# A change to a kernel

A Trainium2 kernel in raw Bass. Each change is traced through the code before it is run; then its result is given, and at the end why.

## The inputs

From the reference program:

~~~python
kernel_name = 'mk_cond_resid_d4_seqx_r4_8db887'
~~~

The reference program's inputs, by name, type and shape:

~~~text
x: float32 [4, 512, 256]
cond_8: float32 [4, 8]
L0_cond_weight: float32 [8, 256, 256]
L0_cond_mask: float32 [256, 256]
L0_cond_bias: float32 [256]
L1_cond_W_up: float32 [8, 512, 256]
L1_cond_b_up: float32 [8, 512]
L1_cond_W_gate: float32 [8, 512, 256]
L1_cond_b_gate: float32 [8, 512]
L1_cond_W_down: float32 [8, 256, 512]
L1_cond_b_down: float32 [8, 256]
L2_cond_skill_gate: float32 [8, 256, 1024]
L2_cond_skill_up: float32 [8, 256, 1024]
L2_cond_skill_down: float32 [8, 1024, 256]
L2_cond_shared_gate: float32 [256, 1024]
L2_cond_shared_up: float32 [256, 1024]
L2_cond_shared_down: float32 [1024, 256]
L3_cond_W_base: float32 [256, 256]
L3_cond_b_base: float32 [256]
L3_cond_As: float32 [8, 16, 256]
L3_cond_Bs: float32 [8, 256, 16]
~~~

## The kernel

This version passes the check below. Parts that the changes do not touch are left out, as marked.

~~~python
from contextlib import ExitStack
import numpy as np
import concourse.bass as bass
from concourse import mybir
F32 = mybir.dt.float32
F32R = mybir.dt.float32r
I32 = mybir.dt.int32
BF16 = mybir.dt.bfloat16
ALU = mybir.AluOpType
ACT = mybir.ActivationFunctionType
AX = mybir.AxisListType
P = 128
B, T, D = 4, 512, 256
E = 8
CB = D // P
H1, H2 = 512, 1024
TILES1, TILES2 = H1 // P, H2 // P
UNITS2 = 3
WT = 3 * D
DOWN0 = 2 * D
W0_PIECES = [(m, first, 2) for m in range(CB) for first in range(0, E, 2)]
PE_EXPERTS = 5
RAW = 8
SPLIT = 4
AHEAD = 2
RANK = 16
LORA_SCALE = 32.0 / RANK
MOE_SCALE = 1.0 / 12
WARMUP = 15
ROUTE_OFF = -3.0e38
C_COND, C_REP, C_B0, C_B3, C_REV, NCOLS = 0, 32, 36, 38, 40, 64
BU, BG, BD, NB1 = 0, TILES1, 2 * TILES1, 2 * TILES1 + CB
BLOCKS = [(1, 0, 0), (2, 0, 0), (2, 0, 1)]
for row in range(1, B):
    BLOCKS += [(1, row, 0), (2, row - 1, 2), (2, row, 0), (2, row, 1)]
BLOCKS += [(2, B - 1, 2)]
SIZE = [TILES1 if layer == 1 else TILES2 for layer, _, _ in BLOCKS]
FIRST = [sum(SIZE[:k]) for k in range(len(BLOCKS))]
NT = sum(SIZE)
TILES = [(n, k, i, *BLOCKS[k]) for k in range(len(BLOCKS)) for i, n in enumerate(range(FIRST[k], FIRST[k] + SIZE[k]))]
def block_at(layer, row, unit=0):
    return BLOCKS.index((layer, row, unit))
def build(nc, x_d, w0_d, mask_d, w1_d, b1_d, w2_d, base_d, lora_a_d, lora_b_d, out_d):
    ctx = ExitStack()
    with ctx:
        def sb(name, shape, dt=F32):
            return ctx.enter_context(nc.sbuf_tensor(name, shape, dt))
        def psum(name, shape):
            return ctx.enter_context(nc.psum_tensor(name, shape, F32))
        def sem(name):
            return ctx.enter_context(nc.semaphore(name))
        primed = sb("primed", [P, len(BLOCKS) + 1])
        rep_scaled = sb("rep_scaled", [P, B])
        b1 = sb("b1", [P, B, NB1])
        r_eq = sb("r_eq", [P, B, E])
        r_rank = sb("r_rank", [P, B, E])
        r_one = sb("r_one", [P, 2, B, E])
        r_cond2 = sb("r_cond2", [P, B, E])
        r_exp = sb("r_exp", [P, B, E])
# ... lines 60 to 77 left out
        act = sb("act", [P, 2, T])
        hid = sb("hid", [P, 2, T])
        hid_hi = sb("hid_hi", [P, 2, T], F32R)
        hid_lo = sb("hid_lo", [P, 2, T], F32R)
        raw = sb("raw", [P, RAW, WT])
        w_hi = sb("w_hi", [P, SPLIT, WT], F32R)
        w_lo = sb("w_lo", [P, SPLIT, WT], F32R)
        cols_w0 = sb("cols_w0", [P, NCOLS + CB * E * D])
        mask = sb("mask", [P, CB * D])
        w0_sum = sb("w0_sum", [P, CB * D])
        w0_masked = sb("w0_masked", [P, CB * D])
        w0_hi = sb("w0_hi", [P, CB * D], F32R)
        w0_lo = sb("w0_lo", [P, CB * D], F32R)
        base = sb("base", [P, CB * D])
        w3 = sb("w3", [P, B, CB * D])
        w3_hi = sb("w3_hi", [P, B, CB * D], F32R)
        w3_lo = sb("w3_lo", [P, B, CB * D], F32R)
        diag = sb("diag", [P, E, P])
        lora_bw_hi = sb("lora_bw_hi", [P, B, D], F32R)
        lora_bw_lo = sb("lora_bw_lo", [P, B, D], F32R)
        lora_a = sb("lora_a", [P, D])
        lora_a_hi = sb("lora_a_hi", [P, D], F32R)
        lora_a_lo = sb("lora_a_lo", [P, D], F32R)
        lora_b = sb("lora_b", [P, D])
        zeros = sb("zeros", [P, 2 * P], BF16)
        ident = sb("ident", [P, P])
        act_ps = psum("act_ps", [P, 2, T])
        lin_ps = psum("lin_ps", [P, 2, T])
        acc_ps = psum("acc_ps", [P, CB, T])
        aux_ps = psum("aux_ps", [P, CB, T])
        x_in = [sem(f"x_in{b}") for b in range(B)]
        w0_in = [sem(f"w0_in{q}") for q in range(len(W0_PIECES))]
        mask_in = sem("mask_in")
        b1_in = [sem(f"b1_in{b}") for b in range(B)]
        lora_b_in = sem("lora_b_in")
        lora_a_in = sem("lora_a_in")
        base_in = sem("base_in")
        raw_in = [sem(f"raw_in{s}") for s in range(RAW)]
        out_stored = sem("out_stored")
        route = sem("route")
        route_exp = sem("route_exp")
        expert_ready = sem("expert_ready")
        ident_ready = sem("ident_ready")
        zeros_ready = sem("zeros_ready")
        primed_ready = sem("primed_ready")
        diag_ready = sem("diag_ready")
        w0_row0_done = sem("w0_row0_done")
        w0_step = sem("w0_step")
        w0_part_step = sem("w0_part_step")
        x1_part_added = sem("x1_part_added")
        x1_part_hi = sem("x1_part_hi")
        w0_masked_ready = sem("w0_masked_ready")
        w0_hi_ready = sem("w0_hi_ready")
        w0_lo_ready = sem("w0_lo_ready")
        l0_done = sem("l0_done")
        l0_added = sem("l0_added")
        x_hi_ready = [sem(f"x_hi_ready{layer}") for layer in range(4)]
        x_lo_ready = [sem(f"x_lo_ready{layer}") for layer in range(4)]
        w_hi_ready = sem("w_hi_ready")
        w_hi_c0_ready = sem("w_hi_c0_ready")
        w_lo_ready = sem("w_lo_ready")
        w_lo_c0_ready = sem("w_lo_c0_ready")
        act_done = sem("act_done")
        lin_done = sem("lin_done")
        act_ready = sem("act_ready")
        hid_ready = sem("hid_ready")
        hid_hi_ready = sem("hid_hi_ready")
        hid_lo_ready = sem("hid_lo_ready")
        down_done = sem("down_done")
        half_done = sem("half_done")
        unit_added = sem("unit_added")
        rep_scaled_ready = sem("rep_scaled_ready")
        lora_bw_ready = sem("lora_bw_ready")
        lora_bw_hi_ready = sem("lora_bw_hi_ready")
        lora_bw_lo_ready = sem("lora_bw_lo_ready")
        lora_a_hi_ready = sem("lora_a_hi_ready")
        lora_a_lo_ready = sem("lora_a_lo_ready")
        lora_done = sem("lora_done")
        w3_lora_ready = sem("w3_lora_ready")
        w3_ready = sem("w3_ready")
        w3_hi_ready = sem("w3_hi_ready")
        w3_lo_ready = sem("w3_lo_ready")
        l3_done = sem("l3_done")
        l3_added = sem("l3_added")
        x_flat = x[:, :, :, :].rearrange("p b c t -> p (b c t)")
        cols = cols_w0[:, 0:NCOLS]
        w0 = cols_w0[:, NCOLS:NCOLS + CB * E * D].rearrange("p (m e d) -> p m e d", m=CB, e=E)
        def x_part(t, b, c):
            return t[:, (b * CB + c) * T:(b * CB + c + 1) * T]
        def x_row(t, b):
            return t[:, b * CB * T:(b + 1) * CB * T]
        lora_bw = w3[:, :, 0:D]
        def w0_piece(m, g):
            return [q for q, (pm, first, count) in enumerate(W0_PIECES) if pm == m and first <= g < first + count][0]
        def w0_half(t, m):
            return t[:, m * CB * P:(m + 1) * CB * P]
        def cond(b, e):
            return cols[:, C_COND + b * E + e:C_COND + b * E + e + 1]
        def lora_bank(g):
            return [aux_ps[:, 0, :], aux_ps[:, 1, :], act_ps[:, 1, :], lin_ps[:, 1, :]][g]
        def l3_bank(b, m, t):
            if b < B - 1:
                return aux_ps[:, m, :]
            return [act_ps[:, 0, :], lin_ps[:, 0, :] if t == 0 else act_ps[:, 1, :]][m]
        L3_PIECES = [(b, m, 0, T) for b in range(B) for m in range(CB)][:-1] + [
            (B - 1, CB - 1, 0, T // 2), (B - 1, CB - 1, T // 2, T // 2)]
        def load_w0(queue, q):
            m, first, count = W0_PIECES[q]
            a = NCOLS + (m * E + first) * D if q else 0
            z = NCOLS + (m * E + first + count) * D
            queue.dma_start(cols_w0[:, a:z], w0_d[:, a:z]).then_inc(w0_in[q], 16)
        block = ctx.enter_context(nc.Block())
        @block.sync
        def _(sp):
            def load_tile(n, src):
                if n >= RAW:
                    sp.wait_ge(w_hi_ready, n - (RAW - 1))
                    sp.wait_ge(w_lo_ready, n - (RAW - 1))
                sp.dma_start(raw[:, n % RAW, :], src).then_inc(raw_in[n % RAW], 16)
            def store(first, end):
                for q in range(first, end):
                    b, m, t, count = L3_PIECES[q]
                    sp.wait_ge(l3_added, q + 1)
                    sp.dma_start(out_d[b, :, m, t:t + count], x[:, b, m, t:t + count]).then_inc(out_stored, 16)
            for q in (0, 1, 2, 3, 4, 5, 7):
                load_w0(sp, q)
            sp.wait_ge(expert_ready, 1)
            for n, k, i, layer, b, u in TILES:
                if i == 0 and (layer, b, u) == (2, 0, 1):
                    sp.wait_ge(expert_ready, 2)
                if i == 0 and u < 2:
                    e = sp.value_load(expert[0:1, u * B + b:u * B + b + 1], min_val=0, max_val=E - 1)
                if u == 2:
                    load_tile(n, w2_d[E, i, :, :])
                else:
                    w_d = w1_d if layer == 1 else w2_d
                    load_tile(n, w_d[bass.ds(e, 1), i, :, :].rearrange("a p n -> (a p) n"))
                if layer == 1 and i == 2:
                    sp.dma_start(b1[:, b, :], b1_d[bass.ds(e, 1), :, :].rearrange("a p n -> (a p) n")).then_inc(b1_in[b], 16)
                if n == 3:
                    sp.dma_start(lora_b[:, :], lora_b_d).then_inc(lora_b_in, 16)
                    sp.dma_start(lora_a[:, :], lora_a_d).then_inc(lora_a_in, 16)
                if n in (5, 10, 14):
                    r = {5: 1, 10: 2, 14: 3}[n]
                    sp.dma_start(x_row(x_flat, r), x_d[r]).then_inc(x_in[r], 16)
                if n == 8:
                    sp.dma_start(base[:, :], base_d).then_inc(base_in, 16)
                if (layer, u, i) == (2, 1, 5) and b >= 1 and b < B - 1:
                    store((b - 1) * CB, b * CB)
            store((B - 2) * CB, len(L3_PIECES))
            sp.wait_ge(out_stored, 16 * len(L3_PIECES))
        @block.tensor
        def _(pe):
            def product(out, hi, lo, cols_of, mov_hi, mov_lo, first, last, done=None, before=None):
                n = len(cols_of)
                for q, c in enumerate(cols_of):
                    if before is not None:
                        before(q)
                    pe.matmul(out, hi[:, c:c + P], mov_hi[q], start=first and q == 0, stop=False)
                    pe.matmul(out, hi[:, c:c + P], mov_lo[q], start=False, stop=False)
                    mm = pe.matmul(out, lo[:, c:c + P], mov_hi[q], start=False, stop=last and q == n - 1)
                if done is not None:
                    mm.then_inc(done, 1)
            def x_block(layer, b):
                def wait(c):
                    pe.wait_ge(x_hi_ready[layer], b * CB + c + 1)
                    pe.wait_ge(x_lo_ready[layer], b * CB + c + 1)
                return wait
            def up_block(n, c, xh, xl):
                hi, lo = w_hi[:, n % SPLIT, :], w_lo[:, n % SPLIT, :]
                if n == 0 and c == 0:
                    pe.wait_ge(w_hi_c0_ready, 1)
                else:
                    pe.wait_ge(w_hi_ready, n + 1)
                if c == 0:
                    if n >= 2:
                        pe.wait_ge(act_ready, n - 1)
                if n < 2 and c == 0:
                    pe.wait_ge(w_lo_c0_ready, n + 1)
                else:
                    pe.wait_ge(w_lo_ready, n + 1)
                product(act_ps[:, n % 2, :], hi, lo, [c * P], xh[c:c + 1], xl[c:c + 1], c == 0, c == CB - 1,
                        act_done if c == CB - 1 else None)
                if c == 0 and n >= 2:
                    pe.wait_ge(hid_ready, n - 1)
                product(lin_ps[:, n % 2, :], hi, lo, [D + c * P], xh[c:c + 1], xl[c:c + 1], c == 0, c == CB - 1,
                        lin_done if c == CB - 1 else None)
            def up(n, xh, xl, before=None):
                hi, lo = w_hi[:, n % SPLIT, :], w_lo[:, n % SPLIT, :]
                pe.wait_ge(w_hi_ready, n + 1)
                pe.wait_ge(w_lo_ready, n + 1)
                pe.wait_ge(act_ready, n - 1)
                if n == TILES1 + 1:
                    pe.wait_ge(w3_lora_ready, 3)
                product(act_ps[:, n % 2, :], hi, lo, [c * P for c in range(CB)], xh, xl, True, True, act_done, before)
                pe.wait_ge(hid_ready, n - 1)
                if n == TILES1 + 1:
                    pe.wait_ge(w3_lora_ready, B)
                product(lin_ps[:, n % 2, :], hi, lo, [D + c * P for c in range(CB)], xh, xl, True, True, lin_done)
            def down(n):
                _, k, i, _, _, _ = TILES[n]
                pe.wait_ge(hid_lo_ready, n + 1)
                hi, lo = w_hi[:, n % SPLIT, :], w_lo[:, n % SPLIT, :]
                split_end = n in (TILES1 - 1, NT - 1)
                for m in range(CB):
                    if n == 0:
                        pe.wait_ge(w0_masked_ready, m + 1)
                    if i == 0 and k >= 1:
                        pe.wait_ge(unit_added, (k - 1) * CB + m + 1)
# ... lines 287 to 289 left out
            def x_parts(b, hi=x_hi, lo=x_lo):
                return [x_part(hi, b, c) for c in range(CB)], [x_part(lo, b, c) for c in range(CB)]
            def sum_row0(m):
                experts = PE_EXPERTS if m == 0 else E
                for g in range(experts):
                    if g == W0_PIECES[w0_piece(m, g)][1]:
                        pe.wait_ge(w0_in[w0_piece(m, g)], 16)
                    pe.wait_ge(diag_ready, g + 1)
                    mm = pe.matmul(acc_ps[:, m, 0:D], diag[:, g, :], w0[:, m, g, :], start=g == 0,
                                   stop=g == experts - 1)
                mm.then_inc(w0_row0_done, 1)
            def layer0(b, m):
                xh, xl = x_parts(b % 2, x0_hi, x0_lo)
                if b == 1:
                    pe.wait_ge(w3_lora_ready, m + 1)
                if b >= 1:
                    pe.wait_ge(l0_added, (b - 1) * CB + m + 1)
                if b >= 2:
                    pe.wait_ge(l3_added, (b - 2) * CB + m + 1)
                pe.wait_ge(w0_hi_ready, b * CB + m + 1)
                pe.wait_ge(w0_lo_ready, b * CB + m + 1)
                product(aux_ps[:, m, :], w0_hi[:, :], w0_lo[:, :], [(m * CB + c) * P for c in range(CB)],
                        xh, xl, True, True, l0_done, x_block(0, b) if m == 0 else None)
# ... lines 313 to 328 left out
            def layer3(b, m):
                pe.wait_ge(w3_hi_ready, b + 1)
                pe.wait_ge(w3_lo_ready, b + 1)
                if b < B - 1:
                    pe.wait_ge(l0_added, (b + 2) * CB)
                xh, xl = x_parts(b)
                for _, _, t, count in [piece for piece in L3_PIECES if piece[:2] == (b, m)]:
                    product(l3_bank(b, m, t)[:, t:t + count], w3_hi[:, b, :], w3_lo[:, b, :],
                            [c * D + m * P for c in range(CB)], [v[:, t:t + count] for v in xh],
                            [v[:, t:t + count] for v in xl], True, True, l3_done, x_block(3, b) if m == 0 else None)
            def layer3_block(b, m, c):
                pe.wait_ge(w3_hi_ready, b + 1)
                pe.wait_ge(w3_lo_ready, b + 1)
                pe.wait_ge(l0_added, B * CB)
                x_block(3, b)(c)
                product(l3_bank(b, m, 0), w3_hi[:, b, :], w3_lo[:, b, :], [c * D + m * P], [x_part(x_hi, b, c)],
                        [x_part(x_lo, b, c)], c == 0, c == CB - 1, l3_done if c == CB - 1 else None)
            pe.wait_ge(zeros_ready, 1)
            for _ in range(WARMUP):
                pe.matmul(aux_ps[:, 1, 0:2 * P], zeros[:, 0:P], zeros[:, :], start=True, stop=True)
            sum_row0(0)
# ... lines 350 to 356 left out
            for n, k, i, layer, b, u in TILES[2:]:
# ... lines 358 to 363 left out
                else:
                    up(n, *x_parts(b), x_block(layer, b) if i == 0 else None)
                    if n < TILES1:
                        down(n - 2)
                    elif n < NT - 2:
                        down(n - 1)
                    elif n == NT - 1:
                        down(n - 2)
                        down(n - 1)
# ... lines 373 to 390 left out
            layer3(B - 1, 1)
        @block.scalar
        def _(act_e):
            def split_weights(n):
                act_e.wait_ge(raw_in[n % RAW], 16 * (n // RAW + 1))
                if n >= SPLIT:
                    act_e.wait_ge(down_done, n - (SPLIT - 1))
                act_e.activation(w_hi[:, n % SPLIT, :], raw[:, n % RAW, :], ACT.Copy).then_inc(w_hi_ready, 1)
            def split_weights0(part):
                if part == 0:
                    act_e.wait_ge(raw_in[0], 16)
                a, z = part * WT // 2, (part + 1) * WT // 2
                act_e.activation(w_hi[:, 0, a:z], raw[:, 0, a:z],
                                 ACT.Copy).then_inc(w_hi_c0_ready if part == 0 else w_hi_ready, 1)
            def activate(n, func, bias):
                act_e.wait_ge(act_done, n + 1)
                if n >= 2:
                    act_e.wait_ge(hid_ready, n - 1)
                act_e.activation(act[:, n % 2, :], act_ps[:, n % 2, :], func, bias=bias).then_inc(act_ready, 1)
            def split_hidden(n):
                act_e.wait_ge(hid_ready, n + 1)
                if n >= 2:
                    act_e.wait_ge(down_done, n - 1)
                act_e.activation(hid_hi[:, n % 2, :], hid[:, n % 2, :], ACT.Copy).then_inc(hid_hi_ready, 1)
            def split_w0(b, m):
                act_e.wait_ge(w0_masked_ready, b * CB + m + 1)
                if b >= 1:
                    act_e.wait_ge(l0_done, b * CB)
                act_e.activation(w0_half(w0_hi[:, :], m), w0_half(w0_masked[:, :], m), ACT.Copy).then_inc(w0_hi_ready, 1)
            def split_x0(b):
                act_e.wait_ge(x_in[b], 16)
                if b >= 2:
                    act_e.wait_ge(l0_done, (b - 1) * CB)
                for c in range(CB):
                    act_e.activation(x_part(x0_hi, b % 2, c), x_part(x_flat, b, c), ACT.Copy).then_inc(x_hi_ready[0], 1)
            def split_x(layer, b, c):
                if layer == 1:
                    act_e.wait_ge(l0_added, b * CB + c + 1)
                else:
                    act_e.wait_ge(unit_added, (block_at(1, b) if layer == 2 else block_at(2, b, 2)) * CB + c + 1)
                act_e.activation(x_part(x_hi, b, c), x_part(x_flat, b, c), ACT.Copy).then_inc(x_hi_ready[layer], 1)
            def split_x1(half):
                if half == 0:
                    act_e.wait_ge(x1_part_added, 1)
                else:
                    act_e.wait_ge(l0_added, 1)
                act_e.activation(x_part(x_hi, 0, 0)[:, half * T // 2:(half + 1) * T // 2],
                                 x[:, 0, 0, half * T // 2:(half + 1) * T // 2],
                                 ACT.Copy).then_inc(x1_part_hi if half == 0 else x_hi_ready[1], 1)
            def split_lora_bw(pair):
                act_e.wait_ge(lora_bw_ready, 2 * pair + 2)
                act_e.activation(lora_bw_hi[:, 2 * pair:2 * pair + 2, :], lora_bw[:, 2 * pair:2 * pair + 2, :],
                                 ACT.Copy).then_inc(lora_bw_hi_ready, 1)
            def copy_lora(g):
                pair, c = g // 2, g % 2
                act_e.wait_ge(lora_done, g + 1)
                act_e.activation(w3[:, 2 * pair:2 * pair + 2, c * D:(c + 1) * D],
                                 lora_bank(g).rearrange("p (b d) -> p b d", b=2), ACT.Copy).then_inc(w3_lora_ready, 1)
            def split_w3(b):
                act_e.wait_ge(w3_ready, b + 1)
                act_e.activation(w3_hi[:, b, :], w3[:, b, :], ACT.Copy).then_inc(w3_hi_ready, 1)
            def func_of(k):
                return ACT.Silu if BLOCKS[k][0] == 1 else ACT.Gelu_apprx_tanh
            def prime(k):
                act_e.activation(primed[:, k:k + 1], zeros[:, k:k + 1], func_of(k)).then_inc(primed_ready, 1)
            def diagonals():
                act_e.wait_ge(ident_ready, 1)
                act_e.wait_ge(w0_in[0], 16)
                for g in range(E):
                    act_e.activation(diag[:, g, :], ident[:, :], ACT.Copy, scale=cond(0, g)).then_inc(diag_ready, 1)
            act_e.wait_ge(zeros_ready, 1)
            act_e.activation(primed[:, len(BLOCKS):], zeros[:, 0:1], ACT.Exp).then_inc(primed_ready, 1)
            act_e.dma_start(mask[:, :], mask_d).then_inc(mask_in, 16)
            act_e.dma_start(x_row(x_flat, 0), x_d[0]).then_inc(x_in[0], 16)
            load_w0(act_e, 6)
            diagonals()
            act_e.wait_ge(route, 2)
            act_e.activation(r_exp[:, :, :], r_prob[:, :, :], ACT.Exp).then_inc(route_exp, 1)
            prime(0)
            split_x0(0)
            split_w0(0, 0)
            split_weights0(0)
            split_w0(0, 1)
            split_weights0(1)
            split_x1(0)
            split_x1(1)
            split_weights(1)
            split_x(1, 0, 1)
            split_weights(2)
            for n, k, i, layer, b, u in TILES:
                if layer == 1 and i == 0:
                    act_e.wait_ge(b1_in[b], 16)
                activate(n, func_of(k), b1[:, b, BU + i:BU + i + 1] if layer == 1 else 0.0)
                if n == 0:
                    split_weights(n + 3)
                if TILES1 <= n < NT - AHEAD:
                    split_weights(n + AHEAD)
                if k == 1 and i == SIZE[1] - 1:
                    split_w0(1, 0)
                    split_w0(1, 1)
                if k >= 2 and i == 1 and BLOCKS[k - 1][0] == 1:
                    split_x(2, BLOCKS[k - 1][1], 0)
                if k >= 2 and i == 1 and BLOCKS[k - 1][0] == 2 and BLOCKS[k - 1][2] == 2:
                    split_x(3, BLOCKS[k - 1][1], 0)
                if k == 2 and i == 4:
                    split_x(1, 1, 0)
                if (layer, u, i) == (2, 1, 3) and 1 <= b < B - 1:
                    split_x(1, b + 1, 0)
                if (layer, b, u, i) == (2, 0, 2, 7) or (layer, u, i) == (2, 0, 6) and b >= 1:
                    split_w3(b)
                if (layer, u, i) == (2, 2, 4) and b < B - 2:
                    split_w0(b + 2, 0)
                    split_w0(b + 2, 1)
                split_hidden(n)
                if n in (0, 1):
                    split_lora_bw(n)
                if n == 1:
                    act_e.wait_ge(lora_a_in, 16)
                    act_e.activation(lora_a_hi[:, :], lora_a[:, :], ACT.Copy).then_inc(lora_a_hi_ready, 1)
                if n == TILES1 - 2:
                    split_weights(n + AHEAD)
                if n == TILES1 - 1:
                    prime(1)
                    split_weights(n + AHEAD)
                    split_x(2, 0, 0)
                    split_x(2, 0, 1)
# ... lines 517 to 535 left out
        def _(dve):
            step = [0]
            def routed(ins):
                step[0] += 1
                ins.then_inc(route, 1)
                dve.wait_ge(route, step[0])
            c8 = cols[:, C_COND:C_COND + B * E].rearrange("p (b e) -> p b e", b=B)
            rev = cols[:, C_REV:C_REV + E].rearrange("p (a e) -> p a e", a=1).to_broadcast([P, B, E])
            def each(t):
                return t.rearrange("p (b a) -> p b a", a=1).to_broadcast([P, B, E])
            def pick(q, values):
                if q:
                    routed(dve.tensor_reduce(r_max[:, q, :], values, AX.X, ALU.max))
                routed(dve.tensor_tensor(r_eq[:, :, :], values, each(r_max[:, q, :]), ALU.is_ge))
                routed(dve.tensor_tensor(r_rank[:, :, :], r_eq[:, :, :], rev, ALU.mult))
                routed(dve.tensor_reduce(r_pick[:, q, :], r_rank[:, :, :], AX.X, ALU.max))
                routed(dve.tensor_tensor(r_one[:, q, :, :], rev, each(r_pick[:, q, :]), ALU.is_equal))
            def chosen(q):
                routed(dve.tensor_scalar(expert_f[:, q, :], r_pick[:, q, :], -1.0, float(E), ALU.mult, ALU.add))
                dve.tensor_copy(expert[:, q * B:(q + 1) * B], expert_f[:, q, :]).then_inc(expert_ready, 1)
            def routing_first():
                dve.wait_ge(w0_in[0], 16)
                routed(dve.tensor_reduce(r_max[:, 0, :], c8, AX.X, ALU.max))
                routed(dve.tensor_tensor(r_prob[:, :, :], c8, each(r_max[:, 0, :]), ALU.subtract))
                pick(0, c8)
                chosen(0)
            def routing_second():
                routed(dve.scalar_tensor_tensor(out=r_cond2[:, :, :].rearrange("p b e -> p (b e)"),
                                                in0=r_one[:, 0, :, :].rearrange("p b e -> p (b e)"), scalar=ROUTE_OFF,
                                                in1=cols[:, C_COND:C_COND + B * E], op0=ALU.mult, op1=ALU.add))
                pick(1, r_cond2[:, :, :])
                chosen(1)
            def routing_softmax():
                dve.wait_ge(route_exp, 1)
                routed(dve.tensor_reduce(r_sum[:, :], r_exp[:, :, :], AX.X, ALU.add))
                routed(dve.reciprocal(r_inv[:, :], r_sum[:, :]))
                routed(dve.tensor_tensor(r_prob[:, :, :], r_exp[:, :, :], each(r_inv[:, :]), ALU.mult))
                for q in range(2):
                    routed(dve.tensor_tensor(r_rank[:, :, :], r_prob[:, :, :], r_one[:, q, :, :], ALU.mult))
                    routed(dve.tensor_reduce(r_two[:, q, :], r_rank[:, :, :], AX.X, ALU.add))
            def routing_total():
                routed(dve.memset(unit_w[:, :, :], 1.0))
                routed(dve.tensor_tensor(r_tot[:, :], r_two[:, 0, :], r_two[:, 1, :], ALU.add))
                routed(dve.reciprocal(r_inv[:, :], r_tot[:, :]))
            def routing_weight(q):
                routed(dve.tensor_tensor(r_w[:, :, q], r_two[:, q, :], r_inv[:, :], ALU.mult))
                routed(dve.tensor_scalar(r_w12[:, :, q], r_w[:, :, q], MOE_SCALE, None, ALU.mult))
                routed(dve.scalar_tensor_tensor(out=unit_w[:, :, q], in0=r_w[:, :, q], scalar=1.0 - MOE_SCALE,
                                                in1=r_w12[:, :, q], op0=ALU.mult, op1=ALU.add))
            def halves(t):
                return t.rearrange("p (m d) -> p m d", m=CB)
            def sum_w0(b, g):
# ... lines 588 to 592 left out
                if g == 0:
                    if b >= 2:
                        dve.wait_ge(w0_masked_ready, b * CB)
                    ins = dve.tensor_scalar(halves(w0_sum[:, :]), w0[:, :, g, :], cond(b, g), None, ALU.mult)
                else:
                    dve.wait_ge(w0_step, (b - 1) * E + g)
                    ins = dve.scalar_tensor_tensor(out=halves(w0_sum[:, :]), in0=w0[:, :, g, :], scalar=cond(b, g),
                                                   in1=halves(w0_sum[:, :]), op0=ALU.mult, op1=ALU.add)
                ins.then_inc(w0_step, 1)
            def part_row0():
                part = w0_half(w0_sum[:, :], 0)
                for q, g in enumerate(range(PE_EXPERTS, E)):
                    dve.wait_ge(w0_in[w0_piece(0, g)], 16)
                    if q == 0:
                        ins = dve.tensor_scalar(part, w0[:, 0, g, :], cond(0, g), None, ALU.mult)
                    else:
                        dve.wait_ge(w0_part_step, q)
                        ins = dve.scalar_tensor_tensor(out=part, in0=w0[:, 0, g, :], scalar=cond(0, g), in1=part,
                                                       op0=ALU.mult, op1=ALU.add)
                    ins.then_inc(w0_part_step, 1)
                dve.wait_ge(w0_part_step, E - PE_EXPERTS)
                dve.wait_ge(w0_row0_done, 1)
                dve.tensor_tensor(part, acc_ps[:, 0, 0:D], part, ALU.add).then_inc(w0_part_step, 1)
            def mask_row0(m):
                if m == 0:
                    dve.wait_ge(mask_in, 16)
                    dve.wait_ge(w0_part_step, E - PE_EXPERTS + 1)
                    total = w0_half(w0_sum[:, :], 0)
                else:
                    dve.wait_ge(w0_row0_done, m + 1)
                    total = acc_ps[:, m, 0:D]
                dve.tensor_tensor(w0_half(w0_masked[:, :], m), total, w0_half(mask[:, :], m),
                                  ALU.mult).then_inc(w0_masked_ready, 1)
            def mask_w0(b):
                dve.wait_ge(w0_step, b * E)
                for m in range(CB):
                    dve.tensor_tensor(w0_half(w0_masked[:, :], m), w0_half(w0_sum[:, :], m), w0_half(mask[:, :], m),
                                      ALU.mult).then_inc(w0_masked_ready, 1)
            def split_w0(b, m):
                dve.wait_ge(w0_hi_ready, b * CB + m + 1)
                dve.tensor_tensor(w0_half(w0_lo[:, :], m), w0_half(w0_masked[:, :], m),
                                  w0_half(w0_hi[:, :].bitcast(F32), m), ALU.subtract).then_inc(w0_lo_ready, 1)
            def split_x0(b, c):
                dve.wait_ge(x_hi_ready[0], b * CB + c + 1)
                dve.tensor_tensor(x_part(x0_lo, b % 2, c), x_part(x_flat, b, c),
                                  x_part(x0_hi, b % 2, c).bitcast(F32), ALU.subtract).then_inc(x_lo_ready[0], 1)
            def split_x(layer, b, c):
                dve.wait_ge(x_hi_ready[layer], b * CB + c + 1)
                dve.tensor_tensor(x_part(x_lo, b, c), x_part(x_flat, b, c), x_part(x_hi, b, c).bitcast(F32),
                                  ALU.subtract).then_inc(x_lo_ready[layer], 1)
            def split_weights(n, part, parts=2):
                a, z = part * WT // parts, (part + 1) * WT // parts
                if n == 0 and part == 0:
                    dve.wait_ge(w_hi_c0_ready, 1)
                else:
                    dve.wait_ge(w_hi_ready, n + 1)
                ins = dve.tensor_tensor(w_lo[:, n % SPLIT, a:z], raw[:, n % RAW, a:z],
                                        w_hi[:, n % SPLIT, a:z].bitcast(F32), ALU.subtract)
                if part == parts - 1:
                    ins.then_inc(w_lo_ready, 1)
                elif n < 2:
                    ins.then_inc(w_lo_c0_ready, 1)
            def hidden(n, bias):
                dve.wait_ge(act_ready, n + 1)
                dve.wait_ge(lin_done, n + 1)
                if bias is None:
                    ins = dve.tensor_tensor(hid[:, n % 2, :], lin_ps[:, n % 2, :], act[:, n % 2, :], ALU.mult)
                else:
                    ins = dve.scalar_tensor_tensor(out=hid[:, n % 2, :], in0=lin_ps[:, n % 2, :], scalar=bias,
                                                   in1=act[:, n % 2, :], op0=ALU.add, op1=ALU.mult)
                ins.then_inc(hid_ready, 1)
            def split_hidden(n):
                dve.wait_ge(hid_hi_ready, n + 1)
                dve.tensor_tensor(hid_lo[:, n % 2, :], hid[:, n % 2, :], hid_hi[:, n % 2, :].bitcast(F32),
                                  ALU.subtract).then_inc(hid_lo_ready, 1)
            def add_l0(b, m):
                dve.wait_ge(l0_done, b * CB + m + 1)
                dve.scalar_tensor_tensor(out=x[:, b, m, :], in0=aux_ps[:, m, :],
                                         scalar=cols[:, C_B0 + m:C_B0 + m + 1], in1=x[:, b, m, :],
                                         op0=ALU.add, op1=ALU.add).then_inc(l0_added, 1)
            def add_x1(half):
                if half == 0:
                    dve.wait_ge(l0_done, 1)
                t, z = half * T // 2, (half + 1) * T // 2
                dve.scalar_tensor_tensor(out=x[:, 0, 0, t:z], in0=aux_ps[:, 0, t:z], scalar=cols[:, C_B0:C_B0 + 1],
                                         in1=x[:, 0, 0, t:z], op0=ALU.add,
                                         op1=ALU.add).then_inc(x1_part_added if half == 0 else l0_added, 1)
            def split_x1(half):
                dve.wait_ge(x1_part_hi if half == 0 else x_hi_ready[1], 1)
                t, z = half * T // 2, (half + 1) * T // 2
                ins = dve.tensor_tensor(x_part(x_lo, 0, 0)[:, t:z], x[:, 0, 0, t:z],
                                        x_part(x_hi, 0, 0)[:, t:z].bitcast(F32), ALU.subtract)
                if half == 1:
                    ins.then_inc(x_lo_ready[1], 1)
            def add_block(k):
                layer, b, u = BLOCKS[k]
                if 0 < k < len(BLOCKS) - 1:
                    dve.wait_ge(down_done, FIRST[k] + SIZE[k])
                if layer == 1:
                    for m in range(CB):
                        if k == 0:
                            dve.wait_ge(*((half_done, 1) if m == 0 else (down_done, SIZE[0])))
                        dve.scalar_tensor_tensor(out=x[:, b, m, :], in0=acc_ps[:, m, :],
                                                 scalar=b1[:, b, BD + m:BD + m + 1], in1=x[:, b, m, :],
                                                 op0=ALU.add, op1=ALU.add).then_inc(unit_added, 1)
                elif k < len(BLOCKS) - 1:
                    dve.scalar_tensor_tensor(out=x_row(x_flat, b), in0=acc_ps[:, :, :].rearrange("p c t -> p (c t)"),
                                             scalar=unit_w[:, b, u:u + 1], in1=x_row(x_flat, b),
                                             op0=ALU.mult, op1=ALU.add).then_inc(unit_added, CB)
                else:
# ... lines 703 to 706 left out
            def add_base(b):
                if b == 0:
                    dve.wait_ge(base_in, 16)
                dve.wait_ge(w3_lora_ready, b + 1)
                dve.tensor_tensor(w3[:, b, :], w3[:, b, :], base[:, :], ALU.add).then_inc(w3_ready, 1)
            def split_w3(b):
                dve.wait_ge(w3_hi_ready, b + 1)
                dve.tensor_tensor(w3_lo[:, b, :], w3[:, b, :], w3_hi[:, b, :].bitcast(F32),
                                  ALU.subtract).then_inc(w3_lo_ready, 1)
            def add_l3(first, end):
                for q in range(first, end):
                    b, m, t, count = L3_PIECES[q]
                    dve.wait_ge(l3_done, q + 1)
                    dve.scalar_tensor_tensor(out=x[:, b, m, t:t + count], in0=l3_bank(b, m, t)[:, t:t + count],
                                             scalar=cols[:, C_B3 + m:C_B3 + m + 1], in1=x[:, b, m, t:t + count],
                                             op0=ALU.add, op1=ALU.add).then_inc(l3_added, 1)
            def between(n, k, i, layer, b, u):
                def both(f, *args):
                    for c in range(CB):
                        f(*args, c)
                if n == TILES1 - 1:
                    add_block(0)
                    both(split_x, 2, 0)
                    split_weights(n + AHEAD, 0, 1)
                if k == 1:
                    if i == 0:
# ... lines 733 to 750 left out
                    if i == 7:
                        both(split_w0, 1)
                        routing_weight(1)
                if k == 2:
# ... lines 755 to 766 left out
                if k >= 2 and i == 1 and BLOCKS[k - 1][0] == 1:
                    both(split_x, 2, BLOCKS[k - 1][1])
                if k >= 2 and i == 1 and BLOCKS[k - 1][0] == 2 and BLOCKS[k - 1][2] == 2:
                    both(split_x, 3, BLOCKS[k - 1][1])
                if (layer, b, u) == (2, 1, 0) and i in (2, 4, 7):
                    sum_w0(3, (2, 4, 7).index(i))
                if (layer, b, u) == (2, 1, 1) and i in (0, 1, 3, 5, 6):
                    sum_w0(3, 3 + (0, 1, 3, 5, 6).index(i))
                if (layer, u, i) == (2, 2, 3) and b < B - 2:
                    mask_w0(b + 2)
                if (layer, u, i) == (2, 2, 4) and b < B - 2:
                    both(split_w0, b + 2)
                if (layer, u, i) == (2, 2, 5) and b < B - 2:
                    both(split_x0, b + 2)
                if (layer, u, i) == (2, 1, 2) and 1 <= b < B - 1:
                    both(add_l0, b + 1)
                if (layer, u, i) == (2, 1, 4) and 1 <= b < B - 1:
                    both(split_x, 1, b + 1)
                if (layer, u, i) == (2, 0, 3) and 1 <= b < B - 1:
                    add_l3((b - 1) * CB, b * CB)
                if (layer, b, u, i) == (2, 0, 2, 6) or (layer, u, i) == (2, 0, 5) and b >= 1:
                    add_base(b)
                if (layer, b, u, i) == (2, 0, 2, 7) or (layer, u, i) == (2, 0, 6) and b >= 1:
                    split_w3(b)
            dve.memset(zeros[:, :], 0.0).then_inc(zeros_ready, 1)
            routing_first()
            dve.tensor_scalar(rep_scaled[:, :], cols[:, C_REP:C_REP + B], LORA_SCALE, None,
                              ALU.mult).then_inc(rep_scaled_ready, 1)
            part_row0()
            mask_row0(0)
            split_x0(0, 0)
            split_x0(0, 1)
            split_w0(0, 0)
            mask_row0(1)
            split_weights(0, 0)
            split_w0(0, 1)
            add_x1(0)
            add_x1(1)
            split_x1(0)
            split_x1(1)
            add_l0(0, 1)
            split_weights(1, 0)
            split_x(1, 0, 1)
            split_weights(0, 1)
            split_weights(1, 1)
            split_weights(2, 0, 1)
            for n, k, i, layer, b, u in TILES:
                if layer == 1 and i == 0:
                    dve.wait_ge(b1_in[b], 16)
                hidden(n, b1[:, b, BG + i:BG + i + 1] if layer == 1 else None)
                ahead = n + 3 if n == 0 else n + AHEAD
                if (n == 0 or n >= TILES1) and ahead < NT:
                    split_weights(ahead, 0)
                if i == 0 and k >= 2:
                    add_block(k - 1)
                split_hidden(n)
                if (n == 0 or n >= TILES1) and ahead < NT:
                    split_weights(ahead, 1)
                if n == TILES1 - 2:
                    split_weights(ahead, 0, 1)
                between(n, k, i, layer, b, u)
            add_block(len(BLOCKS) - 1)
            for c in range(CB):
                split_x(3, B - 1, c)
            add_l3((B - 2) * CB, len(L3_PIECES))
        @block.gpsimd
        def _(pool):
            pool.wait_ge(zeros_ready, 1)
            pool.affine_select(out=ident[:, :], in_=zeros[:, 0:P], pattern=[[1, P]], compare_op=ALU.not_equal, fill=1.0,
                               base=0, channel_multiplier=-1).then_inc(ident_ready, 1)
            pool.wait_ge(rep_scaled_ready, 1)
            pool.wait_ge(lora_b_in, 16)
            for b in range(B):
                pool.tensor_scalar(lora_bw[:, b, :], lora_b[:, :], rep_scaled[:, b:b + 1], None,
                                   ALU.mult).then_inc(lora_bw_ready, 1)
            for b in range(B):
                pool.wait_ge(lora_bw_ready, b + 1)
                pool.wait_ge(lora_bw_hi_ready, b // 2 + 1)
                pool.tensor_tensor(lora_bw_lo[:, b, :], lora_bw[:, b, :], lora_bw_hi[:, b, :].bitcast(F32),
                                   ALU.subtract).then_inc(lora_bw_lo_ready, 1)
            pool.wait_ge(lora_a_hi_ready, 1)
            pool.tensor_tensor(lora_a_lo[:, :], lora_a[:, :], lora_a_hi[:, :].bitcast(F32),
                               ALU.subtract).then_inc(lora_a_lo_ready, 1)
def kernel(x, cond_8, L0_cond_weight, L0_cond_mask, L0_cond_bias, L1_cond_W_up, L1_cond_b_up, L1_cond_W_gate,
           L1_cond_b_gate, L1_cond_W_down, L1_cond_b_down, L2_cond_skill_gate, L2_cond_skill_up, L2_cond_skill_down,
           L2_cond_shared_gate, L2_cond_shared_up, L2_cond_shared_down, L3_cond_W_base, L3_cond_b_base, L3_cond_As,
           L3_cond_Bs):
    import concourse.bacc as bacc
    from concourse.bass_utils import run_bass_kernel_spmd
    def arr(a):
        return np.asarray(a)
    def in_blocks(a):
        a = np.swapaxes(arr(a), -1, -2)
        a = a.reshape(*a.shape[:-2], CB, P, a.shape[-1])
        return np.swapaxes(a, -3, -2)
    def tiles(a, lin, down):
        n, _, h = a.shape
        both = [w.reshape(n, CB, P, h // P, P).transpose(0, 3, 2, 1, 4).reshape(n, h // P, P, D) for w in (a, lin)]
        return np.concatenate([*both, down.reshape(n, h // P, P, D)], axis=-1)
    def by_half(a):
        a = a.reshape(*a.shape[:-1], CB, P)
        return np.swapaxes(a, -3, -2).reshape(*a.shape[:-3], CB * D)
    def swap(a):
        return np.swapaxes(arr(a), -1, -2)
    def with_shared(skill, shared):
        return np.concatenate([arr(skill), arr(shared)[None]], axis=0)
# ... lines 873 to 881 left out
    arrays = {
        "x_in": arr(x).reshape(B, T, CB, P).transpose(0, 3, 2, 1),
        "w0_in": np.concatenate([cols, by_half(in_blocks(L0_cond_weight)).reshape(E, P, CB, D).transpose(
            1, 2, 0, 3).reshape(P, CB * E * D)], axis=1),
        "mask_in": by_half(in_blocks(L0_cond_mask)),
        "w1_in": tiles(swap(L1_cond_W_up), swap(L1_cond_W_gate), swap(L1_cond_W_down)),
        "b1_in": b1,
# ... lines 889 to 897 left out
    args = [nc.dram_tensor(name, a.shape, F32, kind="ExternalInput").ap() for name, a in arrays.items()]
    out = nc.dram_tensor("out", (B, P, CB, T), F32, kind="ExternalOutput").ap()
# ... lines 900 to 903 left out
~~~

## The check

Each version is built for the chip and then run in the instruction-level simulator with its race detector on. The run must end, and the outputs must be finite and agree with the reference within bounds. A version can fail by a data race, a semaphore race, a deadlock, NaN or inf, wrong values, a read of memory that it has not written, or a refusal by the build. The simulator fills memory that was never written with NaN and refuses most reads of bytes that still belong to an earlier tile. The race detector takes semaphore waits and drains, with what follows from them, as order. Queue order serves between TensorE's matmuls and transposes, except in the row-tile case below; on another engine it does not order a compute instruction's write after an earlier compute instruction's read, whatever the distance. It also counts as data races, when nothing orders them, two engines on one PSUM bank and 32-partition quadrant, reads included; two matmuls from different row tiles of one tiling mode into one bank and quadrant; and two Pool instructions in which different Q7 cores both read or both write the same 16 partitions, the cores being counted from each operand's start partition. A wait on an engine's compute instruction covers its earlier compute instructions. Most reads of SBUF or PSUM bytes last written under another tensor's name are refused, padding included.

## Change 1, to the kernel above

~~~diff
--- before.py
+++ after.py
@@ -18,7 +18,7 @@
 UNITS2 = 3
 WT = 3 * D
 DOWN0 = 2 * D
-W0_PIECES = [(m, first, 2) for m in range(CB) for first in range(0, E, 2)]
+W0_PIECES = [(m, first, 2) for m in range(CB) for first in range(0, E, 2)][:-1] + [(1, 6, 1), (1, 7, 1)]
 PE_EXPERTS = 5
 RAW = 8
 SPLIT = 4
@@ -26,7 +26,7 @@
 RANK = 16
 LORA_SCALE = 32.0 / RANK
 MOE_SCALE = 1.0 / 12
-WARMUP = 15
+WARMUP = 16
 ROUTE_OFF = -3.0e38
 C_COND, C_REP, C_B0, C_B3, C_REV, NCOLS = 0, 32, 36, 38, 40, 64
 BU, BG, BD, NB1 = 0, TILES1, 2 * TILES1, 2 * TILES1 + CB
@@ -105,6 +105,7 @@
         lin_ps = psum("lin_ps", [P, 2, T])
         acc_ps = psum("acc_ps", [P, CB, T])
         aux_ps = psum("aux_ps", [P, CB, T])
+        x0_in = [sem(f"x0_in{c}") for c in range(CB)]
         x_in = [sem(f"x_in{b}") for b in range(B)]
         w0_in = [sem(f"w0_in{q}") for q in range(len(W0_PIECES))]
         mask_in = sem("mask_in")
@@ -136,7 +137,7 @@
         w_hi_ready = sem("w_hi_ready")
         w_hi_c0_ready = sem("w_hi_c0_ready")
         w_lo_ready = sem("w_lo_ready")
-        w_lo_c0_ready = sem("w_lo_c0_ready")
+        w_lo_c0_ready = [sem(f"w_lo_c0_ready{n}") for n in range(2)]
         act_done = sem("act_done")
         lin_done = sem("lin_done")
         act_ready = sem("act_ready")
@@ -199,7 +200,7 @@
                     b, m, t, count = L3_PIECES[q]
                     sp.wait_ge(l3_added, q + 1)
                     sp.dma_start(out_d[b, :, m, t:t + count], x[:, b, m, t:t + count]).then_inc(out_stored, 16)
-            for q in (0, 1, 2, 3, 4, 5, 7):
+            for q in (0, 2, 4, 5, 6, 7, 8):
                 load_w0(sp, q)
             sp.wait_ge(expert_ready, 1)
             for n, k, i, layer, b, u in TILES:
@@ -253,7 +254,7 @@
                     if n >= 2:
                         pe.wait_ge(act_ready, n - 1)
                 if n < 2 and c == 0:
-                    pe.wait_ge(w_lo_c0_ready, n + 1)
+                    pe.wait_ge(w_lo_c0_ready[n], 2 - n)
                 else:
                     pe.wait_ge(w_lo_ready, n + 1)
                 product(act_ps[:, n % 2, :], hi, lo, [c * P], xh[c:c + 1], xl[c:c + 1], c == 0, c == CB - 1,
@@ -418,10 +419,13 @@
                     act_e.wait_ge(l0_done, b * CB)
                 act_e.activation(w0_half(w0_hi[:, :], m), w0_half(w0_masked[:, :], m), ACT.Copy).then_inc(w0_hi_ready, 1)
             def split_x0(b):
-                act_e.wait_ge(x_in[b], 16)
+                if b >= 1:
+                    act_e.wait_ge(x_in[b], 16)
                 if b >= 2:
                     act_e.wait_ge(l0_done, (b - 1) * CB)
                 for c in range(CB):
+                    if b == 0:
+                        act_e.wait_ge(x0_in[c], 16)
                     act_e.activation(x_part(x0_hi, b % 2, c), x_part(x_flat, b, c), ACT.Copy).then_inc(x_hi_ready[0], 1)
             def split_x(layer, b, c):
                 if layer == 1:
@@ -458,24 +462,26 @@
                 act_e.wait_ge(w0_in[0], 16)
                 for g in range(E):
                     act_e.activation(diag[:, g, :], ident[:, :], ACT.Copy, scale=cond(0, g)).then_inc(diag_ready, 1)
+            load_w0(act_e, 1)
+            load_w0(act_e, 3)
+            act_e.dma_start(mask[:, :], mask_d).then_inc(mask_in, 16)
+            for c in range(CB):
+                act_e.dma_start(x_part(x_flat, 0, c), x_d[0, :, c, :]).then_inc(x0_in[c], 16)
             act_e.wait_ge(zeros_ready, 1)
             act_e.activation(primed[:, len(BLOCKS):], zeros[:, 0:1], ACT.Exp).then_inc(primed_ready, 1)
-            act_e.dma_start(mask[:, :], mask_d).then_inc(mask_in, 16)
-            act_e.dma_start(x_row(x_flat, 0), x_d[0]).then_inc(x_in[0], 16)
-            load_w0(act_e, 6)
             diagonals()
             act_e.wait_ge(route, 2)
             act_e.activation(r_exp[:, :, :], r_prob[:, :, :], ACT.Exp).then_inc(route_exp, 1)
             prime(0)
+            split_w0(0, 0)
             split_x0(0)
-            split_w0(0, 0)
+            split_w0(0, 1)
             split_weights0(0)
-            split_w0(0, 1)
-            split_weights0(1)
             split_x1(0)
             split_x1(1)
             split_weights(1)
             split_x(1, 0, 1)
+            split_weights0(1)
             split_weights(2)
             for n, k, i, layer, b, u in TILES:
                 if layer == 1 and i == 0:
@@ -642,16 +648,13 @@
                                   ALU.subtract).then_inc(x_lo_ready[layer], 1)
             def split_weights(n, part, parts=2):
                 a, z = part * WT // parts, (part + 1) * WT // parts
-                if n == 0 and part == 0:
-                    dve.wait_ge(w_hi_c0_ready, 1)
-                else:
-                    dve.wait_ge(w_hi_ready, n + 1)
+                dve.wait_ge(w_hi_ready, n + 1)
                 ins = dve.tensor_tensor(w_lo[:, n % SPLIT, a:z], raw[:, n % RAW, a:z],
                                         w_hi[:, n % SPLIT, a:z].bitcast(F32), ALU.subtract)
                 if part == parts - 1:
                     ins.then_inc(w_lo_ready, 1)
-                elif n < 2:
-                    ins.then_inc(w_lo_c0_ready, 1)
+                elif n == 1:
+                    ins.then_inc(w_lo_c0_ready[1], 1)
             def hidden(n, bias):
                 dve.wait_ge(act_ready, n + 1)
                 dve.wait_ge(lin_done, n + 1)
@@ -794,11 +797,10 @@
                               ALU.mult).then_inc(rep_scaled_ready, 1)
             part_row0()
             mask_row0(0)
+            split_w0(0, 0)
             split_x0(0, 0)
             split_x0(0, 1)
-            split_w0(0, 0)
             mask_row0(1)
-            split_weights(0, 0)
             split_w0(0, 1)
             add_x1(0)
             add_x1(1)
@@ -807,6 +809,7 @@
             add_l0(0, 1)
             split_weights(1, 0)
             split_x(1, 0, 1)
+            dve.wait_ge(w_lo_c0_ready[0], 2)
             split_weights(0, 1)
             split_weights(1, 1)
             split_weights(2, 0, 1)
@@ -834,6 +837,10 @@
             pool.wait_ge(zeros_ready, 1)
             pool.affine_select(out=ident[:, :], in_=zeros[:, 0:P], pattern=[[1, P]], compare_op=ALU.not_equal, fill=1.0,
                                base=0, channel_multiplier=-1).then_inc(ident_ready, 1)
+            pool.wait_ge(w_hi_c0_ready, 1)
+            for a, z in ((0, D), (D, D + P)):
+                pool.tensor_tensor(w_lo[:, 0, a:z], raw[:, 0, a:z], w_hi[:, 0, a:z].bitcast(F32),
+                                   ALU.subtract).then_inc(w_lo_c0_ready[0], 1)
             pool.wait_ge(rep_scaled_ready, 1)
             pool.wait_ge(lora_b_in, 16)
             for b in range(B):
~~~

### Trace

1. The hunks, in order.
- `W0_PIECES`: eight pieces become nine; the last pair for m=1 splits into (1,6,1) and (1,7,1).
- `WARMUP` goes from 15 to 16 matmuls into `aux_ps[:, 1, 0:256]`.
- New semaphores `x0_in[0..1]`; `w_lo_c0_ready` becomes two semaphores.
- SP loads w0 pieces 0,2,4,5,6,7,8; ACT loads 1 and 3.
- `up_block` waits `w_lo_c0_ready[n], 2 - n`.
- ACT `split_x0(0)` waits per c; row 0 of x is loaded by two DMAs; ACT's DMAs move ahead of `zeros_ready`.
- ACT prologue reordered: `split_w0(0, 0)` before `split_x0(0)`, `split_w0(0, 1)` before `split_weights0(0)`, `split_weights0(1)` after `split_x(1, 0, 1)`.
- DVE `split_weights` loses its c0 case; DVE prologue drops `split_weights(0, 0)`, moves `split_w0(0, 0)`, adds a wait.
- Pool gains two subtractions into `w_lo[:, 0, 0:384]`.

2. Pieces. The list is 0..3 for m=0 (first 0,2,4,6), 4,5,6 for m=1 (first 0,2,4), 7=(1,6,1), 8=(1,7,1). SP and ACT together load each index once. For q=7, columns run from 64+14·256 to 64+15·256; q=8 takes the last 256. `sum_row0(1)` waits at g=0,2,4,6,7, each time g equals that piece's first: pieces 4..8. `sum_row0(0)` (experts 0..4) waits 0,1,2; `part_row0` (5,6,7) waits 2,3,3.

3. Does `sum_w0`, partly left out, depend on old numbers? DVE passes `w0_row0_done` 2 in `mask_row0(1)` before it, and PE reached that count after pieces 4..8; pieces 0..3 are behind `part_row0` and `w0_row0_done` 1. All the bytes have landed whatever the hidden lines wait for.

4. Row 0 of x. The arrays give x the shape (B, P, CB, T), so `x_d[0, :, c, :]` is [128,512], as is `x_part(x_flat, 0, c)`. ACT waits `x0_in[c]` at 16 before each copy. DVE `split_x0(0, c)` waits `x_hi_ready[0]` c+1, which follows that wait. `add_x1` overwrites x after `l0_done` 1; PE passed `x_lo_ready[0]` 2 for that, so DVE's earlier reads are ordered. No printed wait on `x_in[0]` remains: `split_x0` has `if b >= 1`, and SP fills `x_in` 1..3. Each DMA has its own semaphore, so partial counts cannot mix; the Trainium skill's DMA page says only the full 16 means that all data landed.

5. ACT's early DMAs go to `cols_w0`, `mask` and `x`, which have no earlier reader or writer at these bytes. The removed order behind `zeros_ready` protected nothing there, since `zeros` is not an operand of them. The mask is still covered by `mask_in`.

6. First part of the prologue for deadlock. ACT: `split_w0(0, 0)` needs `w0_masked_ready` 1, from DVE `mask_row0(0)`, which needs `sum_row0(0)`, ACT diagonals (already issued) and `part_row0`. DVE then waits `w0_hi_ready` 1 in `split_w0(0, 0)`, next `x_hi_ready[0]` 1 and 2. ACT issues in that same order. ACT `split_w0(0, 1)` needs `mask_row0(1)`, reached by DVE after those; it needs `sum_row0(1)` on PE, which depends on diagonals and loads. The old DVE order already placed `mask_row0(1)` ahead of `add_x1`, so no wait points backwards.

7. Pool's new work. It waits `w_hi_c0_ready` 1, raised by `split_weights0(0)` after columns 0:384 of `w_hi[:, 0]` and after `raw_in[0]` 16. It writes 0:256 and 256:384, exactly the removed DVE half. SBUF operands, partition starts all 0, F32 inputs with an F32R output: the form used by `lora_bw_lo`. The two writes are disjoint, and each core stays on its own 16 partitions.

8. Counts on the new semaphores. `w_lo_c0_ready[0]`: Pool raises it to 2, PE n=0 waits 2, DVE waits 2. `w_lo_c0_ready[1]`: `split_weights(1, 0)` raises 1 and PE n=1 waits 1. For n=0, c=0 PE reads columns 0:128 and 256:384, both from Pool; value 2 requires both instructions.

9. The sharp question: `w_hi_ready` now counts out of tile order. `split_weights(1)` brings 1, `split_weights0(1)` brings 2, `split_weights(2)` brings 3. Who waits for 1 and means tile 0? PE at n=0, c=1 waits `w_hi_ready` 1 and reads `w_hi` columns 384:512, which come from `split_weights0(1)`. By that wait alone this would be a race. However, the same block then runs `pe.wait_ge(w_lo_ready, n + 1)` before its first product.

10. What does `w_lo_ready` 1 carry? It is raised by DVE `split_weights(0, 1)`. Earlier on DVE stands `split_weights(1, 0)` with `w_hi_ready` 2. Thus value 1 follows `split_weights0(1)`, and it also follows `dve.wait_ge(w_lo_c0_ready[0], 2)`. PE's read of 384:512 is ordered. DVE's own `split_weights(0, 1)`, whose wait is only 1, is ordered by the same earlier wait of 2.

11. The other waiter is SP `load_tile(8)`: `w_hi_ready` 1 and `w_lo_ready` 1 before overwriting raw slot 0. The second brings ACT's last read of raw tile 0, Pool's two reads and DVE's read. For n=9 both counts are 2: tile 1's two DVE halves are done. From n=10 on, the counts match the tile order again.

12. Is there a cycle through the late `split_weights0(1)`? It follows ACT `split_x(1, 0, 1)`, needing `l0_added` 2 from DVE `add_l0(0, 1)`, which precedes `split_weights(1, 0)` on DVE. `l0_done` 2 comes from PE `layer0(0, 1)`, whose call is left out. In the version before, `up_block(1, 0)` already needed DVE's `split_weights(1, 0)`, after `add_l0(0, 1)`; since that version ended, `layer0(0, 1)` stands ahead of `up_block(1, 0)` and likewise of `up_block(0, 1)`. `up_block(0, 0)` needs only `w_hi_c0_ready`, Pool and x half c=0, none behind `l0_done` 2. It closes.

13. Pool delay. The lora products now start after the two subtractions; ACT meets `split_lora_bw(0)` only in tile 0, long after `w_hi_c0_ready`. `rep_scaled` is issued by DVE early and `lora_b` by SP at n=3 without Pool. No cycle.

14. Reuse of slot 0 by tile 4: ACT `split_weights(4)` waits `down_done` 1, which follows PE's waits on Pool and DVE, so Pool's reads of `w_hi` and writes of `w_lo` are ordered. DVE's `split_weights(4, 0, 1)` waits `w_hi_ready` 5, behind the same.

15. `WARMUP` 16 adds one matmul by the same engine to aux bank 1 before any reader. Three more semaphores than before for x and w_lo_c0 plus one piece stay under the 256 on the core, of which some are reserved, by the printed list.

16. Weighing: the riskiest new access is PE's read of `w_hi[:, 0, 384:512]` with `w_hi_ready` already 1 from tile 1; `pe.wait_ge(w_lo_ready, n + 1)`, behind DVE's wait for 2, closes it. What remains is the hidden PE prologue, constrained by the earlier version. The forecast is a pass.

Verdict before the run: it passes the check (chance of passing: 88 in 100).

### Result

The version passed the check. It also gave the right result on a Trainium2 chip.

## Why change 1 passed

A near version failed with a data race:

~~~text
RaceCondition: Single-core race (core 0)
WRITE(raw) without proper synchronization with prior op READ(raw) which is Pool instruction #7, but this WRITE is only synchronized with Pool instructions through #6. The current op is SDMA packets on HWDGE queue of SP (qSPDynamicHW) engines 0,1,2,3,4,5,6,7,8,9,10,11,12,13,14,15 (#19 on engine 0).
Prior Instruction I-6280 :  PL TensorTensor wait:S[w_hi_c0_ready]>=1 out=[dt.float32r@w_lo_set:[[3072, 128], [1, 256]]] in=[dt.float32@raw_set:[[6144, 128], [1, 256]], dt.float32@w_hi_set:[[3072, 128], [1, 256]]] op=AluOpType.subtract 
[cut]
~~~

From that version to this one:

~~~diff
--- before.py
+++ after.py
@@ -255,5 +255,5 @@
                         pe.wait_ge(act_ready, n - 1)
                 if n < 2 and c == 0:
-                    pe.wait_ge(w_lo_c0_ready[n], 1)
+                    pe.wait_ge(w_lo_c0_ready[n], 2 - n)
                 else:
                     pe.wait_ge(w_lo_ready, n + 1)
@@ -810,4 +810,5 @@
             split_weights(1, 0)
             split_x(1, 0, 1)
+            dve.wait_ge(w_lo_c0_ready[0], 2)
             split_weights(0, 1)
             split_weights(1, 1)
@@ -839,6 +840,6 @@
             pool.wait_ge(w_hi_c0_ready, 1)
             for a, z in ((0, D), (D, D + P)):
-                ins = pool.tensor_tensor(w_lo[:, 0, a:z], raw[:, 0, a:z], w_hi[:, 0, a:z].bitcast(F32), ALU.subtract)
-            ins.then_inc(w_lo_c0_ready[0], 1)
+                pool.tensor_tensor(w_lo[:, 0, a:z], raw[:, 0, a:z], w_hi[:, 0, a:z].bitcast(F32),
+                                   ALU.subtract).then_inc(w_lo_c0_ready[0], 1)
             pool.wait_ge(rep_scaled_ready, 1)
             pool.wait_ge(lora_b_in, 16)
~~~

The easiest place to break was the reuse of raw slot 0. Pool's two new subtractions read `raw[:, 0, a:z]`, and SP refills that slot with tile 8. `load_tile` waits only for `w_hi_ready` and `w_lo_ready` at 1, which ACT and DVE raise; nothing in it names a Pool semaphore.

In this version `dve.wait_ge(w_lo_c0_ready[0], 2)` stands before `split_weights(0, 1)`, the instruction that raises `w_lo_ready` to 1. SP's wait therefore covers both Pool reads, since each increments the semaphore.

The near version lacked that DVE wait. Only PE waited on `w_lo_c0_ready[0]`, and SP does not wait for PE there. Its message fits: the raw write from SP's queue is synchronized with Pool only through #6, while the prior read, I-6280 (Pool #7), is 256 columns wide, so it is the first subtraction, `(0, D)`. The tile of that write is not printed; tile 8 is likely.

The deciding rule is in the check's text: semaphore waits and drains, with what follows from them, count as order. The second reordering risk, `w_hi_ready` reaching 1 by tile 1, is closed for PE by `pe.wait_ge(w_lo_ready, n + 1)`, and for DVE's read by the earlier `split_weights(1, 0)`, which waits for 2.

The trace in hindsight. The forecast was right. Step 11 decided it: it followed `load_tile(8)` through `w_lo_ready` 1 to Pool's two reads, with step 10 supplying the DVE wait. That is the place where the near version raced. Step 16 ranked PE's read of `w_hi[:, 0, 384:512]` as the riskiest access instead, a separate risk that is also closed.

Steps 3 and 12 leaned on left-out lines: `sum_w0` in part, and the PE prologue. Step 12 inferred the place of `layer0(0, 1)` from the earlier version having ended. The pass settles that doubt about a hang, as the version ran to its end.

To carry over. When part of a tile's work moves to another engine, check every wait that frees the buffers it reads: the semaphore that releases the slot must follow the new engine's reads, and not only the consumer of its output.
